# A change to a kernel

A Trainium2 kernel in raw Bass for eight cores. Each change is traced through the code before it is run; then its result is given, and at the end why.

## The inputs

The reference program's inputs, by name, type and shape, before any split over the cores:

~~~text
L0_attn_x: float32 [8, 4096, 1024]
L0_attn_W_in: float32 [1024, 1024]
L0_attn_W_alpha: float32 [1024, 1024]
L0_attn_b_alpha: float32 [1024]
L0_attn_W_beta: float32 [1024, 1024]
L0_attn_b_beta: float32 [1024]
L0_attn_W_v: float32 [1024, 1024]
L0_attn_b_v: float32 [1024]
L0_attn_W_out: float32 [1024, 1024]
L0_ffn_gamma1: float32 [1024]
L0_ffn_Wq: float32 [1024, 1024]
L0_ffn_bq: float32 [1024]
L0_ffn_Wdown: float32 [1024, 64]
L0_ffn_bdown: float32 [64]
L0_ffn_Wup: float32 [64, 2048]
L0_ffn_bup: float32 [2048]
L0_ffn_Wo: float32 [1024, 1024]
L0_ffn_bo: float32 [1024]
L0_ffn_gamma2: float32 [1024]
L0_ffn_Wg: float32 [1024, 8]
L0_ffn_bg: float32 [8]
L0_ffn_We: float32 [8, 1024, 1024]
~~~

## The kernel

This version passes the check below. Parts that the changes do not touch are left out, as marked.

~~~python
import contextlib
import numpy as np
import concourse.bass as bass
import concourse.mybir as mybir
from concourse.alu_op_type import AluOpType as OP
from concourse.bass_utils import run_bass_kernel_spmd
F32 = mybir.dt.float32
BF16 = mybir.dt.bfloat16
AF = mybir.ActivationFunctionType
AX = mybir.AxisListType.X
D = 1024
NCH = 8
TT = 512
NB = 4
NT = 8
# ... lines 16 to 20 left out
W0 = 2
NM = 3
NE = 3
NPL = 64
NEV = 18
LA = 5
def n_plain(tau):
    return NPL if tau < W0 else 16 if tau == NT - 1 else 0
# ... lines 29 to 36 left out
def plain_base(tau):
    return sum(n_plain(q) for q in range(tau))
# ... lines 39 to 63 left out
def n_wo(t):
    return npieces(t - 1) - n_abv(t) - n_t2(t) - 2 - sum(n_s0(t)) - sum(a + b for a, b in n_att(t)) - n_end(t)
def split_unit(n):
    tau = 0
# ... lines 68 to 76 left out
    return tau, NEU + 4 * pr + (F_T2, F_T1, F_T4, F_T3)[i - 1], (i - 1, F_PAIRS.index(pr))
# ... lines 78 to 84 left out
def form_unit(g, which):
    tau = g // 2
    return ubase(tau) + 4 * PAIRS[tau].index(F_PAIRS[g]) + POS[which]
def form_halves(g, form):
    return 8 * g + 2 * F_ORDER.index(form) + 2
# ... lines 90 to 92 left out
            if form_unit(g, which) == n:
                return form_halves(g, form)
    return 0
IN_Y = (0, 1, 6)
EVN = (1, 3, 1, 1, 1, 1, 1)
def ev_count(tau, i, tb):
    return NEV * (tau - W0) + 2 * sum(EVN[:i]) + EVN[i] * (tb + 1)
def free_count(tau, i, tb):
    return ev_count(tau, i, tb) - (2 if i == 1 else 0)
def preps(tau, k):
    if k < n_plain(tau):
        return []
    i, sl = block_of(tau, k)
    r, h = sl - 2 * first_pair(tau), width(tau) // 2
    if i == 0:
        return [("A11", sl)] + ([("S1", sl - h)] if r >= h else [])
    if i == 1:
        return ([("S1", sl + h)] if r < h else []) + [("S2", sl)]
    return {2: [], 3: [("A22", sl)], 4: [("S3", sl)], 5: [("A12", sl)], 6: [("S4", sl)]}[i]
def prep_base(tau):
    return sum(7 * width(q) for q in range(W0, tau))
def prep_count(tau, k):
    return prep_base(tau) + sum(len(preps(tau, q)) for q in range(k + 1))
# ... lines 116 to 121 stand in the diff
        if all(f in fs for f in funcs):
            return idx
    raise ValueError(f"no act table set with {funcs}")
def build_program():
    nc = bass.Bass("TRN2", target_bir_lowering=False, dynamic_dma_scratch_size=8192)
    SET_SILU = _act_set_id(nc, [AF.Silu, AF.Tanh, AF.Identity, AF.Copy])
    SET_LNE = _act_set_id(nc, [AF.Ln, AF.Exp, AF.Square, AF.Identity, AF.Copy])
    T = NT * TT
    def dram_in(name, shape, dt=F32):
        return nc.dram_tensor(name, shape, dt, kind="ExternalInput").ap()
    xin = dram_in("x", [T, D])
    xout = nc.dram_tensor("out", [T, D], F32, kind="ExternalOutput").ap()
    wall_d = dram_in("wall", [(NMU + NEU) * 128, 4096])
    wdn_d = dram_in("wdn", [128, 1024])
    wup_d = dram_in("wup", [128, 1024])
    wg_d = dram_in("wg", [128, 64])
    cpf_d = dram_in("cpf", [128, 64])
    cph_d = dram_in("cph", [128, 64])
    bo_d = dram_in("bo", [128, D])
    bgb_d = dram_in("bgb", [128, 32])
    idb_d = dram_in("idb", [128, 128], BF16)
    qm_d = dram_in("qm", [8, 8192], BF16)
    km_d = dram_in("km", [8, 8192], BF16)
# ... lines 145 to 152 left out
    tm = sb("tm", [128, 4096], BF16)
    F1 = sb("F1", [128, 4096], BF16)
# ... lines 155 to 159 left out
    X = sb("X", [128, 8192], BF16)
    Y = sb("Y", [128, 8192], BF16)
# ... lines 162 to 173 left out
    bob = sb("bob", [128, D], F32)
    bgb = sb("bgbs", [128, 32], F32)
    idb = sb("idbs", [128, 128], BF16)
# ... lines 177 to 181 left out
    sml = sb("sml", [128, 128], F32)
# ... lines 183 to 186 left out
    xT = X[:, 0:4096]
    Xf = X[:, :].bitcast(F32)
    tm1 = Y[:, 4096:8192]
# ... lines 190 to 196 left out
    ub = R3
# ... lines 198 to 208 left out
    bk = [ctx.enter_context(nc.psum_tensor(f"bank{i}", [128, 512], F32)) for i in range(8)]
    bkb = [b[:, :].bitcast(BF16) for b in bk]
    s_c1, s_c2, s_bo = sem("s_const1"), sem("s_const2"), sem("s_bo")
    s_sw = sem("s_smallw")
    s_xb = [sem(f"s_xb{i}") for i in range(NB)]
# ... lines 214 to 219 left out
    s_xq = [sem(f"s_xq{i}") for i in range(NB)]
# ... lines 221 to 226 left out
    p_s, p_ptv, p_o, p_wo = sem("p_s"), sem("p_ptv"), sem("p_o"), sem("p_wo")
    p_t3, p_gate, p_ec = sem("p_t3"), sem("p_gate"), sem("p_ec")
    a_xp, a_abv, a_sh, a_ln2, a_h = sem("a_xp"), sem("a_abv"), sem("a_sh"), sem("a_ln2"), sem("a_h")
    a_z, a_q, a_vv, a_p, a_o = sem("a_z"), sem("a_q"), sem("a_vv"), sem("a_p"), sem("a_o")
    a_r3, a_h2, a_ge, a_l1, a_l1a = sem("a_r3"), sem("a_h2"), sem("a_ge"), sem("a_l1"), sem("a_l1a")
    v_set, v_t1, v_sc, v_g, v_x1 = sem("v_set"), sem("v_t1"), sem("v_sc"), sem("v_g"), sem("v_x1")
    v_st2, v_nm2, v_t2, v_k, v_vd = sem("v_st2"), sem("v_nm2"), sem("v_t2"), sem("v_k"), sem("v_vd")
    v_mx, v_rs, v_ptv, v_o, v_u = sem("v_mx"), sem("v_rs"), sem("v_ptv"), sem("v_o"), sem("v_u")
    v_nb3, v_t3, v_gm, v_gt = sem("v_nb3"), sem("v_t3"), sem("v_gm"), sem("v_gt")
    v_st1, v_nm1, v_ev, v_xu = sem("v_st1"), sem("v_nm1"), sem("v_ev"), sem("v_xu")
    v_pr, v_gtc, v_ec = sem("v_pr"), sem("v_gtc"), sem("v_ec")
    p_gt, s_gw, s_gb, a_u = sem("p_gt"), sem("s_gw"), sem("s_gb"), sem("a_u")
    g_set, g_pn, v_fm = sem("g_set"), sem("g_pn"), sem("v_fm")
    s_t1, s_t2, s_wd, g_wd = sem("s_t1"), sem("s_t2"), sem("s_wd"), sem("g_wd")
# ... lines 241 to 243 left out
    def orow(t, j, hl, r):
        oT = tm if t == 0 else F1
# ... lines 246 to 253 left out
    def gt_bank(t):
        return bkb[7 if t < NT - 1 else 3]
    def wbank(t, mc):
        return bk[(4 + mc % 2, 6 + mc % 2, (6, 7, 4, 5)[mc % 4])[min(t, 2)]]
    def t3bank(t, p):
        return bkb[(4, 5, 7, 2)[p] if t == 0 else p]
    def sp_prog(sync):
        sync.dma_start(out=cpf[:, :], in_=cpf_d).then_inc(s_c1, 16)
        sync.dma_start(out=cph[:, :], in_=cph_d).then_inc(s_c1, 16)
        sync.dma_start(out=idb[:, :], in_=idb_d).then_inc(s_c1, 16)
        for b in range(NB):
            sync.dma_start(out=xs[0][:, b * D:(b + 1) * D],
# ... lines 266 to 279 left out
        def load_e(idx):
# ... lines 281 to 286 left out
            elif idx < NE:
# ... lines 288 to 297 left out
        def load_x(t):
# ... lines 299 to 301 left out
            sync.dma_start(out=xs[sl][:, :].rearrange("p (b f) -> p b f", f=D),
                           in_=xin[t * TT:(t + 1) * TT, :].rearrange("(b p) f -> p b f", p=128)
                           ).then_inc(s_x[sl], 16)
        def load_xl(t, b):
            if b >= 2:
                sync.wait_ge(a_l1a, t * 4 + b - 1)
            sync.dma_start(out=xst[b % 2], in_=xin[t * TT + b * 128:t * TT + (b + 1) * 128, :]
                           ).then_inc(s_xl[b % 2], 16)
        def xt_out(t):
            for b in range(NB):
                sync.wait_ge(a_l1a, t * 4 + b + 1)
                sync.dma_start(out=xT.rearrange("p (k n) -> p k n", n=TT)[:, :, b * 128:(b + 1) * 128],
                               in_=tm[:, b * D:(b + 1) * D], transpose=True).then_inc(s_t1, 16)
        done = [0]
        def store(tau, b):
            sync.dma_start(out=xout[tau * TT + b * 128:tau * TT + (b + 1) * 128, :],
                           in_=xs[tau % 2][:, b * D:(b + 1) * D]).then_inc(s_o[tau % 2], 16)
        def ec(t, n):
            tau = t - 1
            for _ in range(n):
                p = done[0]
                done[0] += 1
                k = p - pbase(tau)
                if k % 4 == 3 if k < n_plain(tau) else k % 2 == 1:
# ... lines 326 to 334 stand in the diff
                    store(tau, 2)
                    store(tau, 3)
                if k == npieces(tau) - 1:
                    for tb in range(2):
                        sync.wait_ge(v_ev, ev_count(tau, 6, tb))
                        store(tau, tb)
        sync.wait_ge(s_xb[2], 16)
        load_x(1)
        sync.wait_ge(c_cm, 20)
        for u in range(12):
            wb(u)
        for u in range(2, 6):
            sync.wait_ge(s_cv[u], 16)
        sync.wait_ge(p_abv, 24 + 16)
        sync.dma_start(out=qt[64:72, :], in_=qm_d).then_inc(s_c2, 16)
        sync.dma_start(out=kt[64:72, :], in_=km_d).then_inc(s_c2, 16)
        sync.dma_start(out=bgb[:, :], in_=bgb_d).then_inc(s_c2, 16)
        sync.wait_ge(g_wd, 1)
        sync.dma_start(out=bob[:, :], in_=bo_d).then_inc(s_bo, 16)
        wb(12)
        wb(13)
        for i in range(NE):
            load_e(i)
        for t in range(1, NT):
            m0 = t * NMU
            if t >= 2:
# ... lines 361 to 363 left out
                ec(t, n_abv(t))
                for b in range(NB):
                    sync.wait_ge(a_h, t * 4 + b + 1)
                    sync.dma_start(out=F2[:, :].rearrange("p (k n) -> p k n", n=TT)[:, :, b * 128:(b + 1) * 128],
                                   in_=tm[:, b * D:(b + 1) * D], transpose=True).then_inc(s_t2, 16)
                load_m(m0 + 11)
                load_m(m0 + 12)
                ec(t, 2)
                if t + 1 < NT:
                    load_xl(t + 1, 0)
                    load_xl(t + 1, 1)
                ec(t, n_t2(t) - 2)
            else:
                sync.wait_ge(v_xu, 4)
                load_xl(2, 0)
                load_xl(2, 1)
            ec(t, 1)
            sync.wait_ge(p_wq, t * 8 + 4)
            load_m(m0 + 13)
            ec(t, 1)
            sync.wait_ge(p_wq, t * 8 + 8)
            load_m(m0 + 14)
            ec(t, sum(n_s0(t)))
            for j in range(16):
                ec(t, sum(n_att(t)[j]))
                if t + 1 < NT:
                    if j in (3, 6):
                        load_xl(t + 1, 1 + j // 3)
                    if j == 14 and t > W0:
# ... lines 393 to 405 stand in the diff
                load_m(m0 + 17)
                sync.wait_ge(p_win, t * 8 + 8 + 8)
                load_m(m0 + 18)
                if t + 1 > W0 and t + 2 < NT:
                    if t == W0:
                        sync.wait_ge(s_fo[F_T2], 64)
                    for b in range(NB):
                        sync.dma_start(out=Xf[:, b * D:(b + 1) * D],
                                       in_=xin[(t + 2) * TT + b * 128:(t + 2) * TT + (b + 1) * 128, :]
                                       ).then_inc(s_xq[b], 16)
            ec(t, n_end(t))
        ec(NT, npieces(NT - 1))
        sync.wait_ge(s_o[0], 64 * 4)
        sync.wait_ge(s_o[1], 64 * 4)
    def pool_prog(gp):
        g1b = cpf[:, C_G1:C_G1 + 8].rearrange("p (k o) -> p k o", o=1).broadcast_to((128, 8, 128))
        def ld(h):
            u, hf = h // 2, h % 2
            gp.dma_start(out=stgh[h % 4],
                         in_=wall_d[u * 128:(u + 1) * 128, hf * 2048:(hf + 1) * 2048]).then_inc(s_ld[h % 4], 16)
        def cm(u):
            for hf in range(2):
                h = 2 * u + hf
# ... lines 429 to 480 left out
        gp.dma_start(out=bob[:, :], in_=wdn_d).then_inc(s_wd, 16)
# ... lines 482 to 485 left out
        gp.tensor_tensor(wdnb[:, :].rearrange("p (k n) -> p k n", n=128),
                         bob[:, :].rearrange("p (k n) -> p k n", n=128), g1b, OP.mult).then_inc(g_wd, 1)
# ... lines 488 to 506 left out
        gp.wait_ge(p_wo, 4)
# ... lines 508 to 527 left out
    def pe_prog(pe):
        done = [0]
        def ec_plain(tau, k):
# ... lines 531 to 537 left out
            if k >= n_banks(tau) or tau == 1:
                pe.wait_ge(v_ec, plain_base(tau) + k - n_banks(tau) + 1)
# ... lines 540 to 546 left out
        def ec_block(tau, k):
# ... lines 548 to 551 left out
            if i == 0 and new:
                pe.wait_ge(v_gtc, tau - W0 + 1)
                if n_plain(tau):
                    pe.wait_ge(v_ec, plain_base(tau) + 13 + tb)
# ... lines 556 to 559 left out
            elif new and i > 1:
# ... lines 561 to 569 left out
        def ec(t, n):
            tau = t - 1
            for _ in range(n):
                k = done[0] - pbase(tau)
                (ec_plain if k < n_plain(tau) else ec_block)(tau, k)
                done[0] += 1
        def pieces_out(tau):
            if tau < W0:
                pe.wait_ge(v_ec, plain_base(tau + 1))
            else:
                pe.wait_ge(v_ev, NEV * (tau - W0 + 1))
        def gate_t(tau):
            pe.wait_ge(v_gt, tau + 1)
            for b in range(NB):
                mm = pe.transpose(gt_bank(tau)[0:12, b * 128:(b + 1) * 128], gat[:, b * 12:(b + 1) * 12], idb[:, :])
            mm.then_inc(p_gt, 1)
        def wait_m(t, u):
            idx = t * NMU + u
            if t < 2:
                pe.wait_ge(c_cm, 2 * u + 2)
                return w0s[u]
            pe.wait_ge(s_wm[idx % NM], 16 * len(range(idx, 2 * NMU - 1, -NM)))
            return wm[idx % NM]
        def t1(t, parts):
            for p in parts:
                if p == 0:
# ... lines 596 to 607 stand in the diff
            for mc in range(NCH):
                if mc % 4 == 0:
# ... lines 610 to 617 stand in the diff
                for kc in range(NCH):
                    if t == 1 and mc == 0 and kc == 0:
                        pe.wait_ge(v_t1, 8)
                    if t == 0 and mc == 0 and kc % 2 == 0:
                        pe.wait_ge(v_t1, kc // 2 + 1)
                    mm = pe.matmul(wbank(t, mc)[:, :],
                                   w[:, (mc % 4) * 1024 + kc * 128:(mc % 4) * 1024 + (kc + 1) * 128],
                                   xin_t[:, kc * 512:(kc + 1) * 512],
                                   start=(kc == 0), stop=(kc == NCH - 1))
                mm.then_inc(p_win, 1)
                if t >= 2 and mc == 5:
                    t3(t - 1)
        def abv(t):
            for ci in range(24):
                mc, j = ci // 3, ci % 3
                if ci % 4 == 0:
                    w = wait_m(t, 2 + ci // 4)
                if t < 2 and ci == 0:
                    pe.wait_ge(a_xp, t * 8 + 8)
                if t >= 2 and ci < 4:
                    pe.wait_ge(v_t3, (t - 1) * 8 + 2 * ci + 2)
                if t == 1 and ci in (0, 3):
                    pe.wait_ge(v_x1, 7 if ci == 0 else 8)
                if mc >= 2:
                    pe.wait_ge(a_abv, t * 24 + ci - 5)
                for kc in range(NCH):
                    if t >= 2 and ci == 0:
                        pe.wait_ge(a_xp, t * 8 + kc + 1)
                    mm = pe.matmul(bk[(mc % 2) * 3 + j][:, :],
                                   w[:, (ci % 4) * 1024 + kc * 128:(ci % 4) * 1024 + (kc + 1) * 128],
                                   (F2 if t < 2 else tm)[:, kc * 512:(kc + 1) * 512],
# ... lines 649 to 655 left out
                if t == 0:
                    if ci == 8:
                        t1(1, (0, 1))
                    if ci == 14:
                        t1(1, (2, 3))
# ... lines 661 to 667 left out
        def wout(t, u):
# ... lines 669 to 680 left out
            for kc in range(NCH):
                mm = pe.matmul(b[:, :], F1[:, kc * 512 + tb * 128:kc * 512 + (tb + 1) * 128],
# ... lines 683 to 685 left out
        def t2(t, parts):
            h = F1 if t == 1 else tm
            for p in parts:
                if p == 0:
                    pe.wait_ge(a_h, t * 4 + 4)
                    if t == 1:
                        pe.wait_ge(v_o, 16)
                        pe.wait_ge(a_o, 16)
                if t == 0:
                    bb = bkb[6 + p % 2]
                    if p >= 2:
                        pe.wait_ge(v_t2, 2 * p - 2)
                else:
                    bb = bkb[(4, 5, 0, 1)[p]]
                for q in range(2):
                    for b in range(NB):
                        kc = 2 * p + q
                        mm = pe.transpose(bb[:, q * 512 + b * 128:q * 512 + (b + 1) * 128],
                                          h[:, b * D + kc * 128:b * D + (kc + 1) * 128], idb[:, :])
                mm.then_inc(p_t2, 1)
        def wdn(t):
            hT = tm1 if t == 0 else F2
# ... lines 708 to 712 left out
            for kc in range(NCH):
                if t == 1 or t == 0 and kc >= 5:
                    pe.wait_ge(v_t2, t * 8 + kc + 1)
                elif t == 0 and kc == 0:
# ... lines 717 to 721 left out
        def wq(t):
            hT = tm1 if t == 0 else F2
            if t == 0:
                pe.wait_ge(a_abv, 48 - 3)
            for mc in range(NCH + 1):
                if mc < NCH:
# ... lines 728 to 731 left out
                    elif t == 1:
                        pe.wait_ge(v_u, 7 + mc)
# ... lines 734 to 762 left out
                if t >= 1 and mc in (2, 5):
                    ec(t, 1)
# ... lines 765 to 778 left out
        def pv(t, j):
            pe.wait_ge(v_ptv, t * 16 + j + 1)
            if j >= 2:
                pe.wait_ge(v_o, t * 16 + j - 1)
                pe.wait_ge(a_o, t * 16 + j - 1)
# ... lines 784 to 789 left out
        def att(t):
            if t >= 1:
                ec(t, n_s0(t)[0])
            score(t, 0)
            if t >= 1:
                ec(t, n_s0(t)[1])
            score(t, 1)
            if t >= 1:
                ec(t, n_s0(t)[2])
            for j in range(16):
                if j + 2 < 16:
                    score(t, j + 2)
                if t >= 1:
                    ec(t, n_att(t)[j][0])
                if j >= 1:
                    pv(t, j - 1)
                if j == 0:
                    pe.wait_ge(a_vv, t * 8 + 8)
                    pe.wait_ge(v_vd, t * 8 + 8)
                if j >= 2:
                    pe.wait_ge(v_ptv, t * 16 + j - 1)
                pe.wait_ge(g_pn, t * 16 + j + 1)
                bb = bkb[2 + j % 2]
                for p in range(2):
                    pe.transpose(bb[:, 512 + p * 128:512 + (p + 1) * 128],
                                 vt[:, (2 * j + p) * 128:(2 * j + p + 1) * 128], idb[:, :])
                for g in range(4):
                    mm = pe.transpose(bb[:, g * 128:(g + 1) * 128],
                                      pb[j % 3][:, g * 128:(g + 1) * 128], idb[:, :])
                mm.then_inc(p_ptv, 1)
                if t >= 1:
                    ec(t, n_att(t)[j][1])
                elif j < 8:
                    wout(1, j)
            pv(t, 15)
        def wo(t):
            oT = tm if t == 0 else F1
# ... lines 827 to 833 stand in the diff
                if t == 0 and u in (2, 3):
                    pe.wait_ge(v_t2, 10 + 2 * u)
                if u >= 4:
                    pe.wait_ge(v_u, t * 8 + u - 3)
                for kc in range(NCH):
                    mm = pe.matmul(bk[(u + 2) % 4][:, :],
                                   oT[:, kc * 512 + tb * 128:kc * 512 + (tb + 1) * 128],
                                   (w1 if half else w0)[:, kc * 512:(kc + 1) * 512],
                                   start=(kc == 0), stop=(kc == NCH - 1))
                mm.then_inc(p_wo, 1)
        def t3(t):
            for p in range(4):
                if p == 0:
                    pe.wait_ge(a_h2, t * 4 + 4)
                bb = t3bank(t, p)
                h2 = F1 if t == 0 else F2
                for q in range(2):
                    for b in range(NB):
                        kc = 2 * p + q
                        mm = pe.transpose(bb[:, q * 512 + b * 128:q * 512 + (b + 1) * 128],
                                          h2[:, b * D + kc * 128:b * D + (kc + 1) * 128], idb[:, :])
                mm.then_inc(p_t3, 1)
        def gate(t):
            pe.wait_ge(v_t3, t * 8 + 8)
            for b in range(NB):
                for kc in range(NCH):
                    mm = pe.matmul(gate_bank(t)[:, b * 8:(b + 1) * 8],
                                   h2T[:, kc * 512 + b * 128:kc * 512 + (b + 1) * 128],
                                   wgb[:, kc * 8:(kc + 1) * 8],
                                   start=(kc == 0), stop=(kc == NCH - 1))
            mm.then_inc(p_gate, 1)
        pe.wait_ge(s_c1, 48)
        t1(0, range(4))
        win(0)
        abv(0)
        win(1)
        for u in range(8):
            wout(0, u)
        abv(1)
        wq(0)
        att(0)
        t2(1, range(4))
        wo(0)
        wdn(1)
        for t in range(1, NT):
            if t >= 2:
                abv(t)
                ec(t, n_abv(t))
                for u in range(8):
                    wout(t, u)
                ec(t, n_t2(t))
# ... lines 885 to 891 stand in the diff
        ec(NT - 1, n_end(NT - 1))
        t3(NT - 1)
        ec(NT, 2)
        gate(NT - 1)
        ec(NT, 2)
        gate_t(NT - 1)
        ec(NT, npieces(NT - 1) - 4)
    def act_prog(s):
        def load_set(i):
            s.add_instruction(mybir.InstLoadActFuncSet(
                name=nc.get_next_instruction_name(), act_func_set_id=i, ins=[], outs=[]))
        def ln1_rstd(t):
            s.wait_ge(v_st1, t + 1 if t < 2 else t + 7)
            s.activation(out=sml[:, L1:L1 + 4],
                         in_=st1[:, :].rearrange("p (b k) -> p k b", k=2)[:, 1, :],
                         func=AF.Ln, bias=cpf[:, C_E1:C_E1 + 1])
            s.drain()
            s.activation(out=sml[:, R1:R1 + 4], in_=sml[:, L1:L1 + 4], func=AF.Exp,
                         scale=-0.5).then_inc(a_l1, 1)
        def ln1_app(t, b):
            if b == 0:
                s.wait_ge(v_nm1, t + 1)
                if t == 1:
                    s.wait_ge(p_t1, 4)
            s.activation(out=tm1[:, b * D:(b + 1) * D], in_=xs[t][:, b * D:(b + 1) * D],
# ... lines 917 to 925 left out
        def ln1b_app(t, b):
# ... lines 927 to 929 left out
            s.activation(out=tm[:, b * D:(b + 1) * D], in_=xst[b % 2],
                         func=AF.Identity, scale=sml[:, R1 + b:R1 + b + 1],
                         bias=sml[:, N1 + b:N1 + b + 1]).then_inc(a_l1a, 1)
        def win(t, mcs=range(NCH)):
            for mc in mcs:
                s.wait_ge(p_win, t * 8 + mc + 1)
                s.activation(out=(F2 if t < 2 else tm)[:, mc * 512:(mc + 1) * 512], in_=wbank(t, mc)[:, :],
# ... lines 937 to 977 left out
        def ln2_rstd(t):
            s.wait_ge(v_st2, t + 1)
            var = st2[:, :].rearrange("p (b k) -> p k b", k=2)[:, 1, :]
            l2, r2 = L2[t % 2], R2[t % 2]
# ... lines 982 to 985 left out
            s.activation(out=sml[:, r2:r2 + 8], in_=sml[:, l2:l2 + 8], func=AF.Exp,
                         scale=-0.5).then_inc(a_ln2, 1)
        def ln2_app(t, b):
            r2, n2 = R2[t % 2], N2[t % 2]
# ... lines 990 to 993 left out
            s.activation(out=(F1 if t == 1 else tm)[:, b * D:(b + 1) * D], in_=xs[t % 2][:, b * D:(b + 1) * D],
                         func=AF.Identity, scale=sml[:, r2 + 4 + b:r2 + 5 + b],
                         bias=sml[:, n2 + 4 + b:n2 + 5 + b]).then_inc(a_h, 1)
        def ln2b(t, b):
            n = 4 * t - 6 + b + 1
            l2, r2, n2 = L2[t % 2], R2[t % 2], N2[t % 2]
# ... lines 1000 to 1005 left out
            s.activation(out=sml[:, r2:r2 + 8].rearrange("p (k b) -> p k b", b=4)[:, :, b],
# ... lines 1007 to 1009 left out
            s.activation(out=tm[:, b * D:(b + 1) * D], in_=xs[t % 2][:, b * D:(b + 1) * D],
                         func=AF.Identity, scale=sml[:, r2 + 4 + b:r2 + 5 + b],
# ... lines 1012 to 1046 left out
        def oev(t, j):
# ... lines 1048 to 1050 left out
            o.then_inc(a_o, 1)
# ... lines 1052 to 1072 left out
                    if t <= W0 and j % 3 == 2 and j < 12:
                        ln1b_rstd(t + 1, j // 3)
                    if j % 3 == 0 and 3 <= j <= 12:
                        ln1b_app(t + 1, j // 3 - 1)
            for j in range(13, 16):
                oev(t, j)
        def ln3_first():
            n2 = N2[0]
            for b in range(NB + 1):
                if b < NB:
                    s.wait_ge(v_u, 2 * b + 2)
                    s.activation(out=GB[:, 0:D], in_=ub[:, b * D:(b + 1) * D], func=AF.Square,
                                 bias=sml[:, n2 + b:n2 + b + 1], accum_out=sml[:, SS + b:SS + b + 1])
                    s.drain()
                    s.activation(out=sml[:, L3 + b:L3 + b + 1], in_=sml[:, SS + b:SS + b + 1], func=AF.Ln,
                                 scale=1.0 / D, bias=cpf[:, C_E2:C_E2 + 1])
                    s.drain()
                    s.activation(out=sml[:, RU + b:RU + b + 1], in_=sml[:, L3 + b:L3 + b + 1], func=AF.Exp,
                                 scale=-0.5).then_inc(a_r3, 1)
                if b >= 1:
                    s.wait_ge(v_nb3, b)
                    s.activation(out=F1[:, (b - 1) * D:b * D], in_=ub[:, (b - 1) * D:b * D], func=AF.Identity,
                                 scale=sml[:, RU + b - 1:RU + b],
# ... lines 1096 to 1102 stand in the diff
            s.activation(out=sml[:, L3 + b:L3 + b + 1], in_=sml[:, SS + b:SS + b + 1], func=AF.Ln,
                         scale=1.0 / D, bias=cpf[:, C_E2:C_E2 + 1])
            s.drain()
            s.activation(out=sml[:, RU + b:RU + b + 1], in_=sml[:, L3 + b:L3 + b + 1], func=AF.Exp,
                         scale=-0.5).then_inc(a_r3, 1)
        def ln3_app(t, b):
            s.wait_ge(v_nb3, t * 4 + b + 1)
            s.activation(out=F2[:, b * D:(b + 1) * D], in_=ub[:, b * D:(b + 1) * D], func=AF.Identity,
                         scale=sml[:, RU + b:RU + b + 1],
                         bias=sml[:, NB3 + b:NB3 + b + 1]).then_inc(a_h2, 1)
        def ln3(t):
            for b in range(NB):
                ln3_rstd(t, b)
                if 1 <= b < 3:
                    ln3_app(t, b - 1)
            if t + 1 == NT:
                ln3_app(t, 2)
                ln3_app(t, 3)
                return
            load_set(SET_SILU)
            win(t + 1, (0,))
            ln3_app(t, 2)
            win(t + 1, (1,))
            ln3_app(t, 3)
            win(t + 1, range(2, NCH))
        def gate(t):
            s.wait_ge(v_gm, t + 1)
            for b in range(NB):
# ... lines 1131 to 1136 left out
        for b in range(NB):
# ... lines 1138 to 1145 left out
        for b in range(NB):
# ... lines 1147 to 1154 left out
        for t in range(1, NT):
            if t >= 2:
# ... lines 1157 to 1162 left out
                for b in range(NB):
# ... lines 1164 to 1174 left out
    def dve_prog(v):
# ... lines 1176 to 1182 left out
        def slot(buf, sl):
            return buf[:, sl * D:(sl + 1) * D]
        def prep(tau, k):
            for op, sl in preps(tau, k):
# ... lines 1187 to 1194 left out
                elif op == "S1":
# ... lines 1196 to 1198 left out
                elif op == "S2":
# ... lines 1200 to 1202 left out
                elif op == "A22":
                    v.wait_ge(p_ec, pos(tau, 2, sl) + 1)
                    o = v.tensor_tensor(xk3, rows(1, tb), gcol(G_O + pr * 512 + 256, tb), OP.mult)
                elif op == "S3":
                    v.wait_ge(p_ec, pos(tau, 3, sl) + 1)
                    o = v.tensor_tensor(xk, xk, yk, OP.subtract)
                elif op == "A12":
# ... lines 1210 to 1230 left out
        def fm(n):
            for _ in range(n):
                g, i, c = formed[0] // 8, formed[0] % 8 // 2, formed[0] % 2
                formed[0] += 1
                form = F_ORDER[i]
                t1h, t2h, out = (fbuf[f][:, c * 2048:(c + 1) * 2048] for f in (F_T1, F_T2, form))
                if g == 0 and i == 0:
                    v.wait_ge(p_wq, 16)
                    v.wait_ge(s_cv[10], 16)
                elif g >= 1:
                    v.wait_ge(s_fo[form], 16 * g)
                if form == F_T1:
                    o = v.tensor_tensor(out, unit(g, 1, c), unit(g, 0, c), OP.subtract)
                elif form == F_T3:
                    o = v.tensor_tensor(out, unit(g, 3, c), unit(g, 1, c), OP.subtract)
                elif form == F_T2:
                    v.wait_ge(v_fm, form_halves(g, F_T1))
                    o = v.tensor_tensor(out, unit(g, 3, c), t1h, OP.subtract)
                else:
                    v.wait_ge(v_fm, form_halves(g, F_T2))
                    o = v.tensor_tensor(out, unit(g, 2, c), t2h, OP.subtract)
                o.then_inc(v_fm, 1)
        def ec_form(t, n, at):
            for q in range(n):
# ... lines 1255 to 1260 stand in the diff
            e, half = u // 2, u % 2
            dst = xs[tau % 2][:, tb * D + half * 512:tb * D + (half + 1) * 512]
            v.wait_ge(p_ec, p + 1)
            v.scalar_tensor_tensor(dst, plain_bank(tau, k)[:, :], gatf[:, tb * 8 + e:tb * 8 + e + 1], dst,
                                   OP.mult, OP.add).then_inc(v_ec, 1)
        def ec(t, n):
            if t == 0:
                return
            tau = t - 1
            for _ in range(n):
                k = done[0] - pbase(tau)
                done[0] += 1
                more = tau >= W0 and k + LA < npieces(tau)
                if k < n_plain(tau):
                    ec_plain(tau, k)
                    if more:
                        prep(tau, k + LA)
                    continue
                i, sl = block_of(tau, k)
                if more and (sl < 6 or i == 0):
                    prep(tau, k + LA)
                if sl >= 6:
                    tb = sl % 2
                    bank = bk[6 + tb][:, :]
                    c4 = xs[tau % 2][:, :].rearrange("p (h b f) -> p h b f", h=2, f=D)[:, :, tb]
                    v.wait_ge(p_ec, pbase(tau) + k + 1)
                    if i >= 2:
                        v.wait_ge(v_ev, ev_count(tau, i - 1, tb))
                    if i == 0:
                        v.wait_ge(a_u, 2 * (tau - W0) + tb + 1)
                        add(c4[:, 0, 0:512], U[tb][:, :])
                    elif i == 1:
                        v.tensor_tensor(U[tb][:, :], bank, U[tb][:, :], OP.add).then_inc(v_ev, 1)
                        v.wait_ge(v_ev, free_count(tau, 1, tb))
                        add(c4[:, 1].rearrange("p (n f) -> p n f", f=512), twice(U[tb][:, :]))
                        add(c4[:, 0, 512:D], U[tb][:, :])
                    elif i == 2:
                        add(c4[:, :, 512:D], twice(bank))
                    elif i == 4:
                        add(c4[:, 1].rearrange("p (n f) -> p n f", f=512), twice(bank))
                    else:
                        add({3: c4[:, 1, 0:512], 5: c4[:, 0, 0:512], 6: c4[:, 0, 512:D]}[i], bank)
                    if more and i >= 1:
                        prep(tau, k + LA)
# ... lines 1305 to 1311 left out
        def ln1_bn(t, u):
# ... lines 1313 to 1316 left out
            elif u == 0:
# ... lines 1318 to 1321 left out
            for u in (2 * b, 2 * b + 1):
                v.bn_stats(bst1[:, u * 6:(u + 1) * 6], Xf[:, u * 512:(u + 1) * 512])
        def ln1b_bn(t, b):
            v.wait_ge(s_xl[b % 2], 16 * (2 * (t - 2) + b // 2 + 1))
            for u in (2 * b, 2 * b + 1):
                v.bn_stats(bst1[:, u * 6:(u + 1) * 6], xst[b % 2][:, (u % 2) * 512:(u % 2 + 1) * 512])
        def ln1b_aggr(t, b):
            v.drain()
            v.bn_aggr(st1[:, 2 * b:2 * b + 2], bst1[:, b * 12:(b + 1) * 12]).then_inc(v_st1, 1)
        def ln1b_nm(t, b):
            v.wait_ge(a_l1, 4 * t - 6 + b + 1)
            v.scalar_tensor_tensor(sml[:, N1 + b:N1 + b + 1], st1[:, 2 * b:2 * b + 1], -1.0,
                                   sml[:, R1 + b:R1 + b + 1], OP.mult, OP.mult).then_inc(v_nm1, 1)
        def ln1_aggr(t):
            v.drain()
            for b in range(NB):
                r = v.bn_aggr(st1[:, 2 * b:2 * b + 2], bst1[:, b * 12:(b + 1) * 12])
            r.then_inc(v_st1, 1)
        def ln1_nm(t):
            v.wait_ge(a_l1, t + 1 if t < 2 else t + 7)
            v.scalar_tensor_tensor(sml[:, N1:N1 + 4],
                                   st1[:, :].rearrange("p (b k) -> p k b", k=2)[:, 0, :], -1.0,
                                   sml[:, R1:R1 + 4], OP.mult, OP.mult).then_inc(v_nm1, 1)
# ... lines 1345 to 1352 stand in the diff
                            OP.mult).then_inc(v_g, 1)
        def abv(t):
            for mc in range(NCH):
                v.wait_ge(a_abv, t * 24 + mc * 3 + 1)
                v.tensor_scalar(ta[mc % 2], ta[mc % 2], 0.5, 0.5, OP.mult, OP.add)
                v.wait_ge(a_abv, t * 24 + mc * 3 + 3)
                v.scalar_tensor_tensor(tb_[mc % 2], tb_[mc % 2], 1.0, tv[mc % 2], OP.add, OP.mult)
                v.drain()
                v.tensor_tensor_scan(hb[mc % 2], ta[mc % 2], tb_[mc % 2], hcar[:, mc:mc + 1],
                                     OP.mult, OP.add).then_inc(v_sc, 1)
                if mc >= 1:
                    gmul(t, mc - 1)
                if t == 0 and mc in (2, 4):
                    t1(1, range(mc - 2, mc))
                if t == 1 and mc in (4, 6):
                    t2(0, range(2 * mc - 8, 2 * mc - 4))
                if t >= 2 and mc == 0:
                    gates(t - 1)
                if t == W0 and 1 <= mc <= 6:
                    fm(1)
                if t > W0 and t + 1 < NT:
                    if 1 <= mc <= NB:
                        ln1q_bn(t + 1, mc - 1)
                    if mc == NB + 1:
# ... lines 1377 to 1382 left out
        def x1ev(t, u):
            x1 = xs[t % 2]
            sl = slice(u * 512, (u + 1) * 512)
# ... lines 1386 to 1388 left out
            v.scalar_tensor_tensor(x1[:, sl], bk[6 + u % 2 if t == 1 else u % 4][:, :], 0.5, x1[:, sl],
                                   OP.mult, OP.add).then_inc(v_x1, 1)
            v.drain()
            v.bn_stats(bst[:, u * 6:(u + 1) * 6], x1[:, sl])
        def ln2_aggr(t):
            v.drain()
            for b in range(NB):
# ... lines 1396 to 1400 left out
        def ln2b_nm(t, b):
            r2, n2 = R2[t % 2], N2[t % 2]
            v.wait_ge(a_ln2, 4 * t - 6 + b + 1)
            v.scalar_tensor_tensor(
                sml[:, n2:n2 + 8].rearrange("p (k b) -> p k b", b=4)[:, :, b],
                st2[:, 2 * b:2 * b + 1].broadcast_to((128, 2)), -1.0,
                sml[:, r2:r2 + 8].rearrange("p (k b) -> p k b", b=4)[:, :, b],
                OP.mult, OP.mult).then_inc(v_nm2, 1)
        def ln2_nm(t):
            r2, n2 = R2[t % 2], N2[t % 2]
            v.wait_ge(a_ln2, t + 1)
            v.scalar_tensor_tensor(
                sml[:, n2:n2 + 8].rearrange("p (k b) -> p k b", b=4),
                st2[:, :].rearrange("p (b k) -> p k b", k=2)[:, 0:1, :].broadcast_to((128, 2, 4)), -1.0,
                sml[:, r2:r2 + 8].rearrange("p (k b) -> p k b", b=4),
                OP.mult, OP.mult).then_inc(v_nm2, 1)
        def t2(t, kcs):
            hT = tm1 if t == 0 else F2
            for kc in kcs:
                if kc % 2 == 0:
                    v.wait_ge(p_t2, t * 4 + kc // 2 + 1)
                bb = bkb[(6, 7, 6, 7)[kc // 2] if t == 0 else (4, 5, 0, 1)[kc // 2]]
                v.tensor_copy(hT[:, kc * 512:(kc + 1) * 512],
                              bb[:, (kc % 2) * 512:(kc % 2 + 1) * 512]).then_inc(v_t2, 1)
        def kv(t):
            for hd in range(16):
# ... lines 1427 to 1446 left out
                if hd in (5, 11):
                    ec(t, 1)
# ... lines 1449 to 1459 left out
        def oev(t, j):
# ... lines 1461 to 1463 left out
            o.then_inc(v_o, 1)
        def att(t):
            ec(t, n_s0(t)[0])
            smax(t, 0)
            ec(t, n_s0(t)[1])
            smax(t, 1)
            rsum(t, 0)
            ec(t, n_s0(t)[2])
            for j in range(16):
# ... lines 1473 to 1476 left out
                ec(t, n_att(t)[j][0])
# ... lines 1478 to 1480 left out
                v.tensor_copy(ptv[j % 2][:, :], bkb[2 + j % 2][:, 0:768]).then_inc(v_ptv, 1)
                if j >= 1:
                    oev(t, j - 1)
                if t == 0:
                    if 1 <= j <= 8:
                        x1ev(1, j - 1)
                    if j == 8:
                        ln2_aggr(1)
                    if j == 10:
                        ln2_nm(1)
                elif t > W0 and t + 1 < NT:
                    if j == 1:
                        ln1_nm(t + 1)
                elif t <= W0 and j < 12:
                    if j % 3 == 0:
                        ln1b_bn(t + 1, j // 3)
                    if j % 3 == 1:
                        ln1b_aggr(t + 1, j // 3)
                    if j % 3 == 2:
                        ln1b_nm(t + 1, j // 3)
                if 1 <= t <= W0 and j in (13, 14):
                    fm(1)
                ec(t, n_att(t)[j][1])
            oev(t, 15)
# ... lines 1505 to 1520 stand in the diff
            for b in bs:
                sl = slice(b * D, (b + 1) * D)
                v.scalar_tensor_tensor(x1[:, sl], ub[:, sl], sml[:, n2 + b:n2 + b + 1], x1[:, sl],
                                       OP.add, OP.add).then_inc(v_xu, 1)
        def nb3(t, b):
            n2 = N2[t % 2]
            v.wait_ge(a_r3, t * 4 + b + 1)
            v.tensor_tensor(sml[:, NB3 + b:NB3 + b + 1], sml[:, n2 + b:n2 + b + 1], sml[:, RU + b:RU + b + 1],
                            OP.mult).then_inc(v_nb3, 1)
        def t3(t):
            for kc in range(NCH):
                if kc % 2 == 0:
                    v.wait_ge(p_t3, t * 4 + kc // 2 + 1)
                if t == 0 and kc == 0:
                    v.wait_ge(s_cv[9], 16)
                bb = t3bank(t, kc // 2)
                v.tensor_scalar_mul(h2T[:, kc * 512:(kc + 1) * 512],
                                    bb[:, (kc % 2) * 512:(kc % 2 + 1) * 512],
                                    cpf[:, C_G2 + kc:C_G2 + kc + 1]).then_inc(v_t3, 1)
        def gate(t):
            v.wait_ge(p_gate, t + 1)
            if t == 0:
# ... lines 1543 to 1570 left out
        t1(0, range(4))
# ... lines 1572 to 1588 left out
        nb3(0, 3)
# ... lines 1590 to 1593 left out
        xu(0, range(2, NB))
        gates(0)
        for t in range(1, NT):
            if t >= 2:
                gate(t - 1)
                abv(t)
                gmul(t, NCH - 1)
                ec(t, n_abv(t))
                for b in range(NB):
                    x1ev(t, 2 * b)
                    if b >= 1:
                        ln2b_nm(t, b - 1)
                    x1ev(t, 2 * b + 1)
                    ln2b_aggr(t, b)
                early = n_abv(t) >= 8
                ec(t, early)
                ln2b_nm(t, 3)
                if t == W0:
                    ec_form(t, n_t2(t) - early, (2, 4))
                else:
                    ec(t, n_t2(t) - early)
            kv(t)
            att(t)
            if t <= W0:
                ec_form(t, n_wo(t), ((0, 1, 3, 4, 7, 8, 11, 12, 15, 16, 18, 19, 22, 23), (0, 1, 2, 3, 6, 7))[t - 1])
            else:
# ... lines 1620 to 1625 stand in the diff
                t3(t)
        ec(NT - 1, n_end(NT - 1))
        t3(NT - 1)
        gate(NT - 1)
        gates(NT - 1)
        v.drain()
        ec(NT, 4)
        gate_copy(NT - 1)
        ec(NT, npieces(NT - 1) - 4)
    with ctx, nc.Block() as block:
        block.sync(sp_prog)
        block.gpsimd(pool_prog)
        block.tensor(pe_prog)
        block.scalar(act_prog)
        block.vector(dve_prog)
    return nc
def kernel(**inputs):
    import ml_dtypes
    def arr(n):
        return np.asarray(inputs[n], dtype=np.float32)
    def fm(w):
        return w.reshape(8, 128, 8, 128).transpose(2, 1, 0, 3)
    def tmaj(w):
# ... lines 1649 to 1684 left out
    base = {
# ... lines 1686 to 1692 left out
        "bo": np.ascontiguousarray(np.broadcast_to(arr("L0_ffn_bo").reshape(1, D), (128, D))),
        "bgb": np.ascontiguousarray(np.broadcast_to(np.tile(arr("L0_ffn_bg"), 4), (128, 32))),
        "idb": np.eye(128, dtype=ml_dtypes.bfloat16),
# ... lines 1696 to 1707 left out
~~~

## The check

Each version is built for the chip and then run in the instruction-level simulator with its race detector on. The run must end, and the outputs must be finite and agree with the reference within bounds. A version can fail by a data race, a semaphore race, a deadlock, NaN or inf, wrong values, a read of memory that it has not written, or a refusal by the build. The simulator fills memory that was never written with NaN and refuses most reads of bytes that still belong to an earlier tile.

## Change 1, to the kernel above

~~~diff
--- before.py
+++ after.py
@@ -116,6 +116,10 @@
 def prep_of(tau, op, sl):
     every = [p for q in range(npieces(tau)) for p in preps(tau, q)]
     return prep_base(tau) + every.index((op, sl)) + 1
+def halves_first(t):
+    return 0 < t < NT - 1
+def wo_block(t, u):
+    return (u % 4, u // 4) if halves_first(t) else (u // 2, u % 2)
 def _act_set_id(nc, funcs):
     from concourse.hw_specs import get_activation_tables
     for idx, fs in enumerate(get_activation_tables(nc.m.arch).values()):
@@ -326,9 +330,6 @@
                     sync.wait_ge(p_ec, p + 1)
                     load_e(unit_of(tau, k) + NE)
                 if tau < W0:
-                    if k >= NPL - 4:
-                        sync.wait_ge(v_ec, p + 1)
-                        store(tau, k % 4)
                     continue
                 if p == pos(tau, 5, 4):
                     sync.wait_ge(v_ev, ev_count(tau, 4, 1))
@@ -393,13 +394,17 @@
                         sync.wait_ge(p_ec, pos(t - 1, 5, 7) + 1)
                         sync.wait_ge(v_pr, prep_base(t))
                         xt_out(t + 1)
-            if t <= W0:
+            if t == W0:
                 xt_out(t + 1)
             ec(t, n_wo(t))
-            sync.wait_ge(p_wo, t * 8 + 7)
+            sync.wait_ge(p_wo, t * 8 + (4 if halves_first(t) else 7))
             load_m(m0 + 15)
             sync.wait_ge(p_wo, t * 8 + 8)
             load_m(m0 + 16)
+            if t <= W0:
+                for b in range(NB):
+                    sync.wait_ge(v_ec, plain_base(t - 1) + NPL - 3 + b)
+                    store(t - 1, b)
             if t + 1 < NT:
                 load_x(t + 1)
                 sync.wait_ge(p_win, t * 8 + 8 + 4)
@@ -596,12 +601,12 @@
                     pe.wait_ge(a_l1a, t * 4 + 4)
                 if t == 1 and p >= 2:
                     pe.wait_ge(v_t1, 3 + p)
-                bb = bkb[6 + p % 2 if t == 1 else p]
+                bb = bkb[(p, 6 + p % 2, (4, 5, 0, 1)[p])[t]]
                 for q in range(2):
                     for b in range(NB):
                         kc = 2 * p + q
                         mm = pe.transpose(bb[:, q * 512 + b * 128:q * 512 + (b + 1) * 128],
-                                          tm1[:, b * D + kc * 128:b * D + (kc + 1) * 128], idb[:, :])
+                                          (tm if t == 2 else tm1)[:, b * D + kc * 128:b * D + (kc + 1) * 128], idb[:, :])
                 mm.then_inc(p_t1, 1)
         def win(t):
             xin_t = (F1, tm, X)[min(t, 2)]
@@ -610,8 +615,10 @@
                     w = wait_m(t, mc // 4)
                 if t < 2 and mc >= 2:
                     pe.wait_ge(a_xp, t * 8 + mc - 1)
-                if t >= 2 and mc == 0:
-                    pe.wait_ge(s_t1, 64 * (t - 1))
+                if t == 2 and mc == 0:
+                    pe.wait_ge(v_t1, 12)
+                if t >= 3 and mc == 0:
+                    pe.wait_ge(s_t1, 64 * (t - 2))
                     pieces_out(t - 2)
                 if t >= 2 and mc >= 4:
                     pe.wait_ge(a_xp, t * 8 + mc - 3)
@@ -827,7 +834,7 @@
             w0 = wait_m(t, 12)
             w1 = wait_m(t, 13)
             for u in range(8):
-                tb, half = u // 2, u % 2
+                tb, half = wo_block(t, u)
                 if u == 0:
                     pe.wait_ge(v_o, t * 16 + 16)
                     pe.wait_ge(a_o, t * 16 + 16)
@@ -885,7 +892,12 @@
                 wdn(t)
             wq(t)
             att(t)
-            ec(t, n_wo(t))
+            if t == 1:
+                ec(t, 1)
+                t1(2, range(4))
+                ec(t, n_wo(t) - 1)
+            else:
+                ec(t, n_wo(t))
             wo(t)
             if t + 1 < NT:
                 win(t + 1)
@@ -1096,7 +1108,7 @@
                                  bias=sml[:, NB3 + b - 1:NB3 + b]).then_inc(a_h2, 1)
         def ln3_rstd(t, b):
             n2 = N2[t % 2]
-            s.wait_ge(v_u, t * 8 + 2 * b + 2)
+            s.wait_ge(v_u, t * 8 + (5 + b if halves_first(t) else 2 * b + 2))
             s.activation(out=F2[:, b * D:(b + 1) * D], in_=ub[:, b * D:(b + 1) * D], func=AF.Square,
                          bias=sml[:, n2 + b:n2 + b + 1], accum_out=sml[:, SS + b:SS + b + 1])
             s.drain()
@@ -1255,6 +1267,8 @@
                 ec(t, 1)
                 if q in at:
                     fm(1)
+                if t == 1 and q % 2 == 1 and q < 8:
+                    t1(2, (q // 2,))
         def ec_plain(tau, k):
             p = pbase(tau) + k
             u, tb = plain_unit(tau, k // 4), k % 4
@@ -1345,8 +1359,8 @@
         def t1(t, parts):
             for p in parts:
                 v.wait_ge(p_t1, t * 4 + p + 1)
-                v.tensor_copy((tm if t == 1 else F1)[:, p * 1024:(p + 1) * 1024],
-                              bkb[6 + p % 2 if t == 1 else p]).then_inc(v_t1, 1)
+                v.tensor_copy((F1, tm, xT)[t][:, p * 1024:(p + 1) * 1024],
+                              bkb[(p, 6 + p % 2, (4, 5, 0, 1)[p])[t]]).then_inc(v_t1, 1)
         def gmul(t, mc):
             v.wait_ge(a_sh, t * 8 + mc + 1)
             v.tensor_tensor(F1[:, mc * 512:(mc + 1) * 512], hb[mc % 2], ta[mc % 2],
@@ -1505,16 +1519,20 @@
         def wo(t):
             x1, r2 = xs[t % 2], R2[t % 2]
             for u in range(8):
-                sl = slice(u * 512, (u + 1) * 512)
+                b, half = wo_block(t, u)
+                sl = slice(b * D + half * 512, b * D + (half + 1) * 512)
                 v.wait_ge(p_wo, t * 8 + u + 1)
-                v.scalar_tensor_tensor(ub[:, sl], x1[:, sl], sml[:, r2 + u // 2:r2 + u // 2 + 1],
+                v.scalar_tensor_tensor(ub[:, sl], x1[:, sl], sml[:, r2 + b:r2 + b + 1],
                                        bk[(u + 2) % 4][:, :], OP.mult, OP.add)
                 if t == 0 and u == 0:
                     v.wait_ge(s_bo, 16)
                 v.drain()
-                v.tensor_tensor(ub[:, sl], ub[:, sl], bob[:, (u % 2) * 512:(u % 2 + 1) * 512],
+                v.tensor_tensor(ub[:, sl], ub[:, sl], bob[:, half * 512:(half + 1) * 512],
                                 OP.add).then_inc(v_u, 1)
-                if u in (3, 5, 7):
+                if halves_first(t):
+                    if u >= 6:
+                        nb3(t, u - 6)
+                elif u in (3, 5, 7):
                     nb3(t, u // 2 - 1)
         def xu(t, bs=range(NB)):
             x1, n2 = xs[t % 2], N2[t % 2]
@@ -1620,6 +1638,8 @@
                 ec(t, n_wo(t))
             wo(t)
             xu(t, range(2))
+            if halves_first(t):
+                nb3(t, 2)
             nb3(t, 3)
             xu(t, range(2, NB))
             if t < NT - 1:
~~~

### Trace

1. Hunks in order.
 - `halves_first(t)` is true for t = 1..6. `wo_block` gives (u % 4, u // 4) there, else (u // 2, u % 2).
 - SP `ec`: the stores of tau < 2 leave the piece loop.
 - SP main: `xt_out(t + 1)` for t <= 2 becomes t == 2 only. The `p_wo` threshold before `load_m(m0 + 15)` becomes 4 for halves-first t. The stores of tau 0 and 1 come after the second `load_m`.
 - PE `t1`: t = 2 reads `tm` and writes banks 4, 5, 0, 1.
 - PE `win`: t = 2 waits `v_t1` 12; t >= 3 waits `s_t1` 64*(t-2) and `pieces_out(t - 2)`.
 - PE `wo`: block order. PE main at t = 1: one piece, `t1(2, range(4))`, the remaining pieces.
 - ACT `ln3_rstd`: the `v_u` threshold.
 - DVE `ec_form`: `t1(2, (q // 2,))` at q = 1, 3, 5, 7 for t = 1. DVE `t1`: copies to `xT`. DVE `wo`: slices, `nb3` places. DVE main: an added `nb3(t, 2)`.

2. `wo` order. At t = 1, u = 0..3 are half 0 of blocks 0..3 and u = 4..7 are half 1. PE uses `w0` for half 0 only, so p_wo = 8+4 = 12 frees unit 12, and 16 frees unit 13. DVE's `sl` is b*1024 + half*512, the statistic is `r2 + b`, and `bob` is sliced by half. These agree with PE's tb, half. The bank (u+2) % 4 is the same on both sides, and `u >= 4` waits v_u 8+u-3, the release of the bank used four steps before. Closed.

3. `ln3_rstd` and `nb3`. Block b is complete after u = 4+b, which is v_u = 8+5+b; the line waits exactly that. DVE after u = 6 (v_u 15) calls nb3(0), which needs a_r3 = 5; ACT needs v_u 13 for it. nb3(1) after u = 7 needs v_u 14. nb3(2) and nb3(3) need 15 and 16, already given. ACT's rstd(2) follows `ln3_app(t, 0)`, which needs v_nb3 from nb3(0); `ln3_app(t, 1)` needs nb3(1). Each nb3 is issued before the one that depends on it, and each once per b. At t = 0 and 7 the old branch remains, and the extra nb3(2) is guarded. No cycle.

4. SP stores. For t = 1 the waits are v_ec 0+61+b, that is 61..64. Is piece 60+b the last write to block b? In `ec_plain` tb = k % 4, so yes. The pieces of tau 0 all come before `wo(1)` on DVE, since DVE and PE have no `n_end` call inside the loop, so the 64 is reached. Then `load_x(2)` overwrites xs[0]; its waits, lines 299 to 301, are left out. Nothing printed is broken.

5. The counts of `s_t1` and `v_t1`. `xt_out` now runs first at t = 2, for tile 3, giving 64; win(3) waits 64*1. Tile 7 gives 320 = 64*5. v_t1 is 4+4+4 = 12 for win(2). Closed.

6. The dropped `pieces_out(0)` in win(2), which writes banks 6, 7, 4, 5. May DVE still read a piece of tau 0? PE passed `wo(1)` u = 7 with v_u >= 12, which DVE raises after `ec_form`, with a `v.drain()` between. All tau 0 pieces and all four t1(2) copies are finished. Closed.

7. `wo(1)` after t1(2): u = 2 and u = 3 write banks 0 and 1, which DVE's t1 copies p = 2, 3 read at q = 5, 7. At t = 0 there is `pe.wait_ge(v_t2, 10 + 2 * u)`; at t = 1 nothing direct. PE's last piece k = 63 waits `v_ec` >= 64 - n_banks. The form positions reach 23, so n_wo(1) is at least 24; with at most 8 banks DVE is then past q = 15, beyond the copy at q = 7. Ordered.

8. Can DVE's t1(2) deadlock? DVE reaches p = 0 after piece q = 1, which PE issues after all four transposes; p_t1 = 9..12 are posted. PE's t1(2) itself waits for no DVE copy. No cycle. Its data: `a_l1a` 12 means that ln1_app of tiles 0, 1 is finished and `ln1b_app(2, 0..3)` wrote `tm`, the operand now read. `xT` is the destination the removed DMA had.

9. Who last used banks 4, 5, 0, 1 when PE's t1(2) writes them? Attention at t = 0 runs `wout(1, j)`, whose results `x1ev` reads from banks 6 and 7. Probabilities and vt go to `bkb[2 + j % 2]`. Scores run two ahead of j, which needs two more banks. The pv lines 784 to 789 are left out, so their bank is inferred: the pv result is guarded by `v_o` and `a_o` at j-1, a two-deep rotation. Banks 2 and 3 do not fit, since the transposes of j wait for `v_ptv` and `g_pn`, and pv(j-1) has waited oev only up to j-3. Banks 4 and 5 remain.

10. A cross-check: `t2(1)` follows `att(0)` and begins in bank 4. It reads F1, while att(0)'s output is `tm` by `oT = tm if t == 0`. Yet it has `pe.wait_ge(v_o, 16)` and `pe.wait_ge(a_o, 16)`. The need those waits meet is the release of banks 4 and 5 from the final `oev` reads.

11. Does t1(2) have such a wait? Its first part has only `pe.wait_ge(a_l1a, t * 4 + 4)`; the other wait is for t == 1. The last attention wait on PE is in `pv(1, 15)`: v_o and a_o >= 16+14 = 30, so oev(13) is finished. oev(14), in bank 4, and oev(15), in bank 5, are not awaited. ACT raises the last `a_l1a` in `ln1b_app(2, 3)` at j = 12, before its loop `for j in range(13, 16): oev(t, j)`, so that wait does not cover them.

12. Could the single `ec(t, 1)` before t1(2) close this? Its printed wait is `v_ec` >= k - n_banks + 1, a count of earlier pieces. DVE issues those no later than `ec(t, n_att(t)[j][1])` at j = 15, before its own oev(15), and no DVE piece waits for ACT's `a_o`. Parts of ec_plain (531 to 537, 540 to 546) are left out; nothing printed there names `a_o`. The 32s are awaited first in `wo(1)` at u == 0, after the transposes.

13. The consequence: PE transposes into bank 4 or 5 while ACT or DVE may still read the pv result there. The Trainium skill's PSUM page says that two engines on one bank and quadrant must be held apart by a semaphore and that the chip does not arbitrate. ACT's queue being in order does not order PE against it.

14. Weighing: the block reorder, the stores and the counts close. The remaining fault is the bank reuse in t1(2) at t = 1 without the `v_o`/`a_o` wait that t2(1) carries. The bank of pv rests on inference, supported by t2(1). A race detector would see the ACT read of oev(15) and the PE write unordered on any schedule. Forecast: a PSUM data race.

Verdict before the run: it fails with a data race (chance of passing: 13 in 100).

### Result

The version failed with a data race.

~~~text
PsumBankConflict: PSUM bank conflict (core 0): PE WRITE(bank4) and the earlier DVE READ(bank4) both use PSUM bank 4, partitions 0-31, and nothing orders them: the earlier instruction is DVE instruction #472 and engine PE is only synchronized with DVE instructions through #470.
Prior Instruction I-17561 : DVE TensorCopy out=[dt.bfloat16@F1_set+262592:[[4096, 64], [16, 2], [512, 8], [1, 8]]] in=[dt.float32@bank4_set+64:[[512, 64], [256, 2], [1, 64]]]  update:S[v_o]++1
Current Instruction I-3714 :  PE Matmult out=[dt.bfloat16@bank4_set:[[1024, 128], [1, 128]]] in=[dt.bfloat16@idbs_set:[[128, 128], [1, 128]], dt.bfloat16@tm_set:[[4096, 128], [1, 128]]] start_tensor_calc=True stop_tensor_calc=True is_transpose=True tile_size=(128, 128) tile_position=(0, 0) 
~~~

## Trying a fix

Step 11 found this fault. The message's DVE #472 updates v_o and reads bank4, and PE Matmult I-3714 transposes tm into it. PE is ordered after DVE only through #470. Its first transpose of t1(2) needs v_o and a_o at 32, because both engines run oev.

~~~diff
--- before.py
+++ after.py
@@ -600,4 +600,7 @@
                 if p == 0:
                     pe.wait_ge(a_l1a, t * 4 + 4)
+                if t == 2 and p == 0:
+                    pe.wait_ge(v_o, 32)
+                    pe.wait_ge(a_o, 32)
                 if t == 1 and p >= 2:
                     pe.wait_ge(v_t1, 3 + p)
~~~

Both counts reach 32 with oev(1, 15), which needs only pv(1, 15) and work that PE has already issued, so the waits cannot deadlock. They release banks 4 and 5 from both readers. The risk is a hidden second fault: a left-out wait on the old s_t1 counts, or an earlier user of X that is ordered before the removed DMA but not before the DVE copies into xT. Chance of passing: 77 in 100.

The patched version passed the check.

The run shows that the two waits together remove the reported fault and cause no deadlock; neither risk in the forecast showed. The version was not run on a chip. It cures the fault and gives up the overlap of `t1(2)` with the last `oev`. The cause says the "first transpose of t1(2) needs v_o and a_o at 32"; under step 9's inferred rotation bank 4 needs 31, and 32 is for bank 5. No run tested either wait alone.

## Why change 1 failed

The rule that decides the case is in the message and in the Trainium skill's PSUM page: two engines' accesses to one bank and quadrant must be ordered; the page adds that the chip does not arbitrate between them, so an overlap there would raise an error and spoil data (not run).

Before the change PE had no `t1(2)`; after `att(1)`, `wo` at u == 0 waited for both counts to reach 32 before PE wrote banks 4 and 5 in `win(2)`; the banks of the plain pieces between are left out.

The trace in hindsight. The forecast of the trace was right, and step 11 decided it. Steps 9 and 10 inferred banks 4 and 5, because the `pv` lines are left out; the message confirms bank 4. Step 12 argued through `oev(15)` and `a_o`, and did not say why the piece wait misses DVE's `oev(14)`, which precedes the last attention `ec` call on DVE (how many pieces that call runs is left out); the #470 limit settles that doubt. Step 14 put forward the ACT read of `oev(15)`, while the message reports a DVE read in bank 4; the ACT pair was not tested alone. Step 7 leaned on unseen `n_banks`, with at most 8 as its bound; the patched version passed with no direct wait added there.

To carry over. When a PE write is moved in directly after attention, check that it is ordered after the last evacuations of every bank it reuses: a wait inside a two-deep rotation leaves the final two reads uncovered.
